# A change to a kernel

A Trainium2 kernel in raw Bass. Each change is traced through the code before it is run; then its result is given, and at the end why.

## The inputs

From the reference program:

~~~python
kernel_name = 'mk_conv_seq_d2_conv_nhwc384_r4_8acd6d'
~~~

The reference program's inputs, by name, type and shape:

~~~text
x: float32 [16, 16, 16, 96]
L0_conv_n1_g: float32 [96]
L0_conv_n1_b: float32 [96]
L0_conv_w_in: float32 [96, 192]
L0_conv_b_in: float32 [192]
L0_conv_k_conv: float32 [3, 3, 1, 192]
L0_conv_on_g: float32 [192]
L0_conv_on_b: float32 [192]
L0_conv_w_out: float32 [192, 96]
L0_conv_b_out: float32 [96]
L0_conv_n2_g: float32 [96]
L0_conv_n2_b: float32 [96]
L0_conv_w1: float32 [96, 384]
L0_conv_b1: float32 [384]
L0_conv_w2: float32 [384, 96]
L0_conv_b2: float32 [96]
L1_conv_norm1_scale: float32 [96]
L1_conv_norm1_bias: float32 [96]
L1_conv_Wu: float32 [96, 96]
L1_conv_bu: float32 [96]
L1_conv_Wg: float32 [96, 96]
L1_conv_bg: float32 [96]
L1_conv_A: float32 [96, 96]
L1_conv_norm2_scale: float32 [96]
L1_conv_norm2_bias: float32 [96]
L1_conv_mlp_w1: float32 [96, 384]
L1_conv_mlp_b1: float32 [384]
L1_conv_mlp_w2: float32 [384, 96]
L1_conv_mlp_b2: float32 [96]
~~~

## The kernel

This version passes the check below. Parts that the changes do not touch are left out, as marked.

~~~python
from contextlib import ExitStack
import concourse.bass as bass
from concourse import mybir
F32 = mybir.dt.float32
F32R = mybir.dt.float32r
ALU = mybir.AluOpType
ACT = mybir.ActivationFunctionType
IMAGES, SIDE, D = 16, 16, 96
INNER, HIDDEN, STEPS = 2 * D, 4 * D, 8
DECAY, GAIN = 0.6, 0.4
P = 128
TOKENS = SIDE * SIDE
TILES = IMAGES // 2
TILE = 2 * TOKENS
CHUNKS = TILE // P
HB = INNER - P
HJ = HIDDEN // P
ROW = SIDE + 1
IMG = ROW * ROW
LEAD = ROW + 1
TAPS = [(dy, dx) for dy in (-1, 0, 1) for dx in (-1, 0, 1)]
EPS0, EPS1 = 1e-5, 1e-6
COLS = (["n1_g", "n1_b", "b_inA", "b_inB"] + [f"kA{t}" for t in range(9)] + [f"kB{t}" for t in range(9)]
# ... lines 24 to 27 left out
W1 = {"Wu": (0, 96), "Wg": (96, 192), "A": (192, 288), "m1": (288, 672), "m2": (672, 960)}
def tile_known(t):
    return not isinstance(t, int) or 0 <= t < TILES
def is_last(t):
    return isinstance(t, int) and t == TILES - 1
def wait(engine, sem, count):
    if not isinstance(count, int) or count > 0:
        engine.wait_ge(sem, count)
def build(nc, x, cols_d, rows_d, w0_d, w1_d, mix_d, ident_d, out):
    x_d = x.rearrange("(t i p) f -> t p i f", i=2, p=P)
    out_d = out.rearrange("(t i p) f -> t p i f", i=2, p=P)
    with ExitStack() as ctx:
        def sb(name, cols, dt=F32, rows=P):
            return ctx.enter_context(nc.sbuf_tensor(name, [rows, cols], dt))
        def sem(name):
            return ctx.enter_context(nc.semaphore(name))
        bank = [ctx.enter_context(nc.psum_tensor(f"bank{b}", [P, 512], F32)) for b in range(8)]
# ... lines 45 to 47 left out
        w1 = sb("w1", 960)
        mix = sb("mix", 2 * TOKENS)
        ident = sb("ident", P)
        ones = sb("ones", P)
        onbA, onbB = sb("onbA", P), sb("onbB", P)
        wi_f, w1_f, m1_f, w3_f = sb("wi_f", 384), sb("w1_f", 384), sb("m1_f", 384), sb("w3_f", 288)
        wi_h, w1_h, m1_h, w3_h = (sb(n, c, F32R) for n, c in (("wi_h", 384), ("w1_h", 384), ("m1_h", 384), ("w3_h", 288)))
        wi_l, w1_l, m1_l, w3_l = (sb(n, c, F32R) for n, c in (("wi_l", 384), ("w1_l", 384), ("m1_l", 384), ("w3_l", 288)))
        woA_f, woB_f = sb("woA_f", D), sb("woB_f", D)
        woA, woB0, woB1 = sb("woA", D), sb("woB0", D), sb("woB1", D)
        a_i, a_half, wuT = sb("a_i", D), sb("a_half", D), sb("wuT", D)
        bias = sb("bias", 16)
        brow = sb("brow", D)
        B = {n: bias[:, k:k + 1] for k, n in enumerate(
            ["inA", "inB", "b1_0", "b1_1", "b1_2", "m1_0", "m1_1", "m1_2", "u", "u_neg_half", "g_half", "v_half"])}
        def col(name, n=P):
            k = COLS.index(name)
            return cols[0:n, k:k + 1]
        x_all = sb("x_all", TILES * CHUNKS * D)
        st1, mv1, rs1, ng1 = sb("st1", 24), sb("mv1", 8), sb("rs1", 4), sb("ng1", 4)
        st2, mv2, rs2, ng2 = sb("st2", 24), sb("mv2", 8), sb("rs2", 4), sb("ng2", 4)
        stm, mvm, rsm = sb("stm", 24), sb("mvm", 8), sb("rsm", 4)
        st3, mv3, rs3 = sb("st3", 24), sb("mv3", 8), sb("rs3", 4)
        st4, mv4, rs4, ng4 = sb("st4", 24), sb("mv4", 8), sb("rs4", 4), sb("ng4", 4)
# ... lines 72 to 76 left out
        SPAN_A, SPAN_B = LEAD + 2 * IMG + LEAD, LEAD + IMG + LEAD
        pA, pB = sb("pA", SPAN_A), sb("pB", SPAN_B)
        cA, cB = sb("cA", (2 * SIDE + 1) * SIDE), sb("cB", TOKENS)
        local = sb("local", 2 * 2 * INNER)
        mixed = sb("mixed", 2 * 2 * INNER)
        mcA, mcB = sb("mcA", TILE), sb("mcB", TOKENS)
        xb, x2 = sb("xb", CHUNKS * D), sb("x2", CHUNKS * D)
        hid = sb("hid", HJ * TILE)
        th, nu, vh, q, h8 = (sb(n, TILE) for n in ("th", "nu", "vh", "q", "h8"))
        x4, x4b, y = sb("x4", CHUNKS * D), sb("x4b", CHUNKS * D), sb("y", CHUNKS * D)
        hid1 = sb("hid1", HJ * TILE)
        s = {n: sem(n) for n in (
            "cols_loaded", "ident_loaded", "rows_loaded", "w0_loaded", "w0_loaded2", "mix_loaded", "w1_loaded", "ones_set", "pads_zero", "prep", "prep_psum",
            "x_loaded", "bn1_step", "mv1_ready", "ln1_step", "xn1_ready", "trx_done", "x1_split", "x1_lo",
            "p_psum", "p_ready", "tap0_done", "conv_step", "cT_done", "local_ready", "mix_done", "mixed_ready",
            "bnm_step", "mvm_ready", "lnm_step", "mtr_done", "mc_ready", "wout_done", "xb_ready", "x2_ready",
            "bn2_step", "mv2_ready", "ln2_step", "xn2_ready", "x2b_ready", "tr2_done", "x2_split", "x2_lo",
            "hid_psum", "gelu_done", "w2_done", "x3_ready",
            "bn3_step", "mv3_ready", "ln3_step", "xn3_ready", "tr3_done", "x3_split", "x3_lo", "ugv_psum",
            "ugv_ready", "bits_set", "seeded", "step_done", "q_ready", "h8_ready", "trh_done", "x4_ready",
            "bn4_step", "mv4_ready", "ln4_step", "xn4_ready", "x4b_ready", "tr4_done", "x4_split", "x4_lo",
            "hid1_psum", "gelu1_done", "m2_done", "y_ready", "y_stored")}
        block = ctx.enter_context(nc.Block())
        def x_tile(t):
            return x_all[:, bass.ts(t, CHUNKS * D)]
        def half(h):
            return slice(h * TOKENS, (h + 1) * TOKENS)
        def rec(k, h):
            return bank[REC_BANK[2 * h + k % 2]][0:D, 0:TOKENS]
# ... lines 106 to 119 left out
        def vgu_bank(t):
            return (2, 3, T_BANK) if isinstance(t, int) and t == 0 else M1_BANK
        def tap_views(k):
            dy, dx = TAPS[k]
            at = LEAD + dy * ROW + dx
            shifted = (pA[:, at:at + (2 * SIDE + 1) * ROW], pB[:, at:at + SIDE * ROW])
            return [(acc[:, :].rearrange("c (r w) -> c r w", w=SIDE),
                     src.rearrange("c (r w) -> c r w", w=ROW)[:, :, 0:SIDE])
                    for acc, src in zip((cA, cB), shifted)]
        @block.sync
        def _(sp):
            sp.dma_start(x_tile(0).rearrange("p (i f) -> p i f", i=2), x_d[0]).then_inc(s["x_loaded"], 16)
            sp.dma_start(w0[:, 0:W0_EARLY], w0_d[:, 0:W0_EARLY]).then_inc(s["w0_loaded"], 16)
            sp.dma_start(w0[:, W0_EARLY:], w0_d[:, W0_EARLY:]).then_inc(s["w0_loaded2"], 16)
            def load_x(t):
                sp.wait_ge(s["x_loaded"], 16 * t)
                sp.dma_start(x_tile(t).rearrange("p (i f) -> p i f", i=2), x_d[t]).then_inc(s["x_loaded"], 16)
            load_x(1)
            sp.dma_start(mix[:, :].rearrange("p (k n) -> p k n", k=2),
                         mix_d.rearrange("(k p) n -> p k n", p=P)).then_inc(s["mix_loaded"], 16)
            load_x(2)
            sp.dma_start(w1[:, :], w1_d).then_inc(s["w1_loaded"], 16)
            for t in range(3, TILES):
                load_x(t)
# ... lines 144 to 149 left out
        def _(pool):
            pool.memset(ones[:, :], 1.0).then_inc(s["ones_set"], 1)
            for constant, value in ((power, -0.5), (minus, -1.0), (eps0, EPS0), (eps1, EPS1)):
                pool.memset(constant[:, :], value).then_inc(s["ones_set"], 1)
            for zeroed in (pA, pB, woB0, woB1):
                pool.memset(zeroed[:, :], 0.0).then_inc(s["pads_zero"], 1)
            pool.wait_ge(s["ones_set"], 5)
            def split_low(lo, v, hi):
                return pool.tensor_tensor(lo[0:D, :], v[0:D, :], hi[0:D, :].bitcast(F32), ALU.subtract)
            def inverse_std(rs, mv, eps, step, done):
                pool.tensor_tensor(rs[:, :], mv[:, 1:8:2], eps[:, :], ALU.add).then_inc(step, 1)
                pool.wait_ge(step, done + 1)
                pool.tensor_tensor(rs[:, :], rs[:, :], power[:, :], ALU.pow).then_inc(step, 1)
            def minus_mean(ng, mv, step):
                pool.tensor_tensor(ng[:, :], mv[:, 0:8:2], minus[:, :], ALU.mult).then_inc(step, 1)
            def normalize(xn, v, ng, rs, ready):
                for k in range(CHUNKS):
                    pool.tensor_scalar(xn[:, k * D:(k + 1) * D], v[:, k * D:(k + 1) * D], ng[:, k:k + 1],
                                       rs[:, k:k + 1], ALU.add, ALU.mult).then_inc(ready, 1)
            def add_row(res, v, row, ready):
                pool.tensor_tensor(res.rearrange("p (k c) -> p k c", c=D),
                                   v.rearrange("p (k c) -> p k c", c=D),
                                   row.unsqueeze(1).broadcast_to([P, CHUNKS, D]), ALU.add).then_inc(ready, 1)
            def body0(i):
                n, f, c, m, g = i + 2, i + 1, i, i - 1, i - 2
                if tile_known(f):
                    pool.wait_ge(s["x1_split"], 2 * f + 2)
                    wait(pool, s["p_psum"], 2 * f)
                    split_low(xl1, xc1, xh1).then_inc(s["x1_lo"], 1)
                if tile_known(g):
                    add_row(x_tile(g), x2[:, :], rows[:, D:2 * D], s["x2b_ready"])
                if tile_known(n):
                    pool.wait_ge(s["mv1_ready"], 4 * n + 4)
                    wait(pool, s["xn1_ready"], 4 * n)
                    minus_mean(ng1, mv1, s["ln1_step"])
                    inverse_std(rs1, mv1, eps0, s["ln1_step"], 4 * n + 1)
                    pool.wait_ge(s["ln1_step"], 4 * n + 3)
                    pool.tensor_tensor(ng1[:, :], ng1[:, :], rs1[:, :], ALU.mult).then_inc(s["ln1_step"], 1)
                if tile_known(g):
                    pool.wait_ge(s["x2_split"], 2 * g + 2)
                    wait(pool, s["hid_psum"], 3 * g)
                    split_low(xl2, xc2, xh2).then_inc(s["x2_lo"], 1)
                if tile_known(m):
                    pool.wait_ge(s["mvm_ready"], 4 * m + 4)
                    inverse_std(rsm, mvm, eps0, s["lnm_step"], 2 * m)
                    pool.wait_ge(s["mv2_ready"], 4 * m + 4)
                    minus_mean(ng2, mv2, s["ln2_step"])
                    inverse_std(rs2, mv2, eps0, s["ln2_step"], 3 * m + 1)
                    wait(pool, s["tr2_done"], m)
                    pool.wait_ge(s["ln2_step"], 3 * m + 3)
                if tile_known(c):
                    pool.wait_ge(s["x_loaded"], 16 * c + 16)
                    if isinstance(i, int) and i == 0:
                        pool.wait_ge(s["prep"], PREP_BROW)
                    wait(pool, s["x2_ready"], 4 * c)
                    add_row(xb[:, :], x_tile(c), brow[:, :], s["xb_ready"])
                if tile_known(m):
                    normalize(xn2, x2, ng2, rs2, s["xn2_ready"])
            def ln3_std(n):
                if tile_known(n):
                    pool.wait_ge(s["mv3_ready"], 4 * n + 4)
                    wait(pool, s["xn3_ready"], 4 * n)
                    inverse_std(rs3, mv3, eps1, s["ln3_step"], 2 * n)
            def ln3_low(f):
                if tile_known(f):
                    pool.wait_ge(s["x3_split"], 2 * f + 2)
                    wait(pool, s["ugv_psum"], 3 * f)
                    split_low(xl3, xc3, xh3).then_inc(s["x3_lo"], 1)
            def head(i):
                if i == TILES - 2:
                    ln3_std(0)
                if i == TILES - 1:
                    ln3_low(0)
                    ln3_std(1)
            def turn():
                body0(TILES + 1)
                ln3_low(1)
                ln3_std(2)
# ... lines 228 to 242 left out
            run(pool, body0, body1, turn, head)
        @block.scalar
        def _(act):
            act.dma_start(cols[:, :], cols_d).then_inc(s["cols_loaded"], 16)
            act.dma_start(ident[:, :], ident_d).then_inc(s["ident_loaded"], 16)
            act.dma_start(rows[:, :], rows_d.broadcast_to([P, 3 * D])).then_inc(s["rows_loaded"], 16)
            def split_high(xc, xh, src, done):
                act.activation(xc, src, ACT.Copy).then_inc(done, 1)
                act.activation(xh, src, ACT.Copy).then_inc(done, 1)
            def gelu0(g, banks):
                wait(act, s["w2_done"], g)
                for j in range(HJ):
                    act.wait_ge(s["hid_psum"], 3 * g + j + 1)
                    act.activation(hid[:, j * TILE:(j + 1) * TILE], bank[banks[j]][:, :], ACT.Gelu,
                                   bias=B[f"b1_{j}"]).then_inc(s["gelu_done"], 1)
            def split3(f):
                if tile_known(f):
                    act.wait_ge(s["tr3_done"], f + 1)
                    wait(act, s["x3_lo"], f)
                    wait(act, s["ugv_psum"], 3 * f)
                    split_high(xc3[0:D, :], xh3[0:D, :], bank[T_BANK][0:D, :], s["x3_split"])
            def normalize1(n):
                if not tile_known(n):
                    return
                act.wait_ge(s["ln1_step"], 4 * n + 4)
                act.wait_ge(s["x_loaded"], 16 * n + 16)
                wait(act, s["trx_done"], n)
                xt = x_tile(n)
                for k in range(CHUNKS):
                    act.activation(xn1[:, k * D:(k + 1) * D], xt[:, k * D:(k + 1) * D], ACT.Identity,
                                   bias=ng1[:, k:k + 1], scale=rs1[:, k:k + 1]).then_inc(s["xn1_ready"], 1)
            def padded_images(f):
                if not tile_known(f):
                    return
                act.wait_ge(s["p_psum"], 2 * f + 2)
                if isinstance(f, int) and f == 0:
                    act.wait_ge(s["pads_zero"], 4)
                    act.wait_ge(s["prep"], PREP_BIAS0)
                padded = (pA[:, LEAD:LEAD + 2 * IMG].rearrange("c (i r w) -> c i r w", i=2, w=ROW),
                          pB[:, LEAD:LEAD + IMG].rearrange("c (i r w) -> c i r w", i=1, w=ROW))
                for grp, psum in enumerate((bank[2][:, :], bank[3][:, 0:TOKENS])):
                    wait(act, s["conv_step"], 16 * f + grp - 1)
                    act.activation(padded[grp][:, :, 0:SIDE, 0:SIDE],
                                   psum.rearrange("c (i r w) -> c i r w", r=SIDE, w=SIDE),
                                   ACT.Identity, bias=B[("inA", "inB")[grp]]).then_inc(s["p_ready"], 1)
                for grp, (acc, src) in enumerate(tap_views(0)):
                    wait(act, s["cT_done"], 2 * f + grp - 1)
                    act.wait_ge(s["p_ready"], 2 * f + 1 + grp)
                    act.activation(acc, src, ACT.Copy, scale=col(("kA0", "kB0")[grp]))\
                       .then_inc(s["tap0_done"], 1)
            def body0(i):
                n, f, m, g = i + 2, i + 1, i - 1, i - 2
                if tile_known(m):
                    for k in range(2):
                        if k == 0:
                            act.wait_ge(s["cT_done"], 2 * m + 2)
                            wait(act, s["mix_done"], 2 * m)
                        act.activation(local[:, k * 384:(k + 1) * 384], bank[4 + k][:, 0:384],
                                       ACT.Copy).then_inc(s["local_ready"], 1)
                if isinstance(i, int) and i == TILES:
                    split3(0)
                if tile_known(f):
                    act.wait_ge(s["trx_done"], f + 1)
                    wait(act, s["x1_lo"], f)
                    wait(act, s["p_psum"], 2 * f)
                    split_high(xc1[0:D, :].rearrange("c (i p a) -> c i a p", i=2, a=2),
                               xh1[0:D, :].rearrange("c (i p a) -> c i a p", i=2, a=2),
                               bank[0][0:D, :].rearrange("c (i a p) -> c i a p", i=2, a=2), s["x1_split"])
                if tile_known(m):
                    wait(act, s["mtr_done"], m)
                    wait(act, s["mvm_ready"], 4 * m)
                    for a in range(2):
                        act.wait_ge(s["mix_done"], 2 * m + a + 1)
                        act.activation(mixed[:, a * 384:(a + 1) * 384], bank[4 + a][:, 0:384],
                                       ACT.Copy).then_inc(s["mixed_ready"], 1)
                if tile_known(g):
                    act.wait_ge(s["tr2_done"], g + 1)
                    wait(act, s["x2_lo"], g)
                    wait(act, s["hid_psum"], 3 * g)
                    split_high(xc2[0:D, :], xh2[0:D, :], bank[1][0:D, :], s["x2_split"])
                if tile_known(m):
                    act.wait_ge(s["mtr_done"], m + 1)
                    wait(act, s["wout_done"], m)
                    act.activation(mcA[:, :], bank[4][:, :], ACT.Copy).then_inc(s["mc_ready"], 1)
                    act.activation(mcB[:, :], bank[5][:, 0:TOKENS], ACT.Copy).then_inc(s["mc_ready"], 1)
                first_w_in = isinstance(i, int) and i == -1
                if first_w_in:
                    padded_images(f)
                else:
                    normalize1(n)
                if isinstance(i, int) and i == TILES:
                    evac_ugv(0)
                    for k in range(2):
                        act.wait_ge(s["bits_set"], 2 * k + 2)
                        seed(0, k)
                if tile_known(g) and not is_last(g):
                    gelu0(g, (6, 7, 6))
                if not first_w_in:
                    padded_images(f)
                else:
                    normalize1(n)
            def evac_ugv(c):
                v_bank, g_bank, u_bank = vgu_bank(c)
                act.wait_ge(s["ugv_psum"], 3 * c + 1)
                wait(act, s["seeded"], 14 * c)
                act.activation(vh[0:D, :], bank[v_bank][0:D, :], ACT.Identity,
                               bias=B["v_half"][0:D]).then_inc(s["ugv_ready"], 1)
                act.wait_ge(s["ugv_psum"], 3 * c + 2)
                wait(act, s["q_ready"], QS * c)
                act.activation(th[0:D, :], bank[g_bank][0:D, :], ACT.Tanh, bias=B["g_half"][0:D],
                               scale=0.5).then_inc(s["ugv_ready"], 1)
                act.wait_ge(s["ugv_psum"], 3 * c + 3)
                wait(act, s["h8_ready"], c)
                act.activation(nu[0:D, :], bank[u_bank][0:D, :], ACT.Identity, bias=B["u_neg_half"][0:D],
                               scale=-0.5).then_inc(s["ugv_ready"], 1)
                act.wait_ge(s["ugv_ready"], 3 * c + 1)
            def seed(c, k):
                if tile_known(c):
                    for h in range(2):
                        if k != 1:
                            wait(act, s["q_ready"], QS * c + (2 * k - 2 + h if k else h - 1))
                        act.activation(rec(k, h), vh[0:D, half(h)], ACT.Copy).then_inc(s["seeded"], 1)
            def turn():
                seed(0, 2)
                seed(0, 3)
                body0(TILES + 1)
                seed(0, 4)
                split3(1)
                seed(0, 5)
                seed(0, 6)
                gelu0(TILES - 1, M1_BANK)
                act.preload_act_table(ACT.Gelu_apprx_tanh)
            def body1(i):
                f, c, m, g = i + 1, i, i - 1, i - 2
                def gelu(j):
                    if tile_known(g):
                        if j == 0:
                            wait(act, s["m2_done"], g)
                        act.wait_ge(s["hid1_psum"], 3 * g + j + 1)
                        act.activation(hid1[:, j * TILE:(j + 1) * TILE], bank[M1_BANK[j]][:, :],
                                       ACT.Gelu_apprx_tanh, bias=B[f"m1_{j}"]).then_inc(s["gelu1_done"], 1)
# ... lines 384 to 404 left out
        def _(dve):
            def stats(st, mv, chunk, step, ready, t, between):
                for k in range(CHUNKS):
                    dve.bn_stats(st[:, 6 * k:6 * k + 6], chunk(k)).then_inc(step, 1)
                between(0)
                dve.wait_ge(step, 4 * t + 4)
                between(1)
                for k in range(CHUNKS):
                    dve.bn_aggr(mv[:, 2 * k:2 * k + 2], st[:, 6 * k:6 * k + 6]).then_inc(ready, 1)
            count = [0]
            def prep(instruction):
                count[0] += 1
                instruction.then_inc(s["prep"], 1)
                return count[0]
            def prep_now():
                return count[0]
            def split_weight(v, hi, lo, width, done):
                dve.wait_ge(s["prep"], done)
                high = prep(dve.tensor_copy(hi[0:D, 0:width], v[0:D, 0:width]))
                dve.wait_ge(s["prep"], high)
                return prep(dve.tensor_tensor(lo[0:D, 0:width], v[0:D, 0:width],
                                              hi[0:D, 0:width].bitcast(F32), ALU.subtract))
            def w0s(name, n=P):
                return w0[0:n, W0[name][0]:W0[name][1]]
            def w1s(name, n=P):
                return w1[0:n, W1[name][0]:W1[name][1]]
            def scaled(res, v, factor, scale2=None):
                return prep(dve.tensor_scalar(res, v, factor, scale2, ALU.mult, ALU.bypass if scale2 is None else ALU.mult))
            def setup_w_in():
                dve.wait_ge(s["cols_loaded"], 16)
                dve.wait_ge(s["w0_loaded"], 16)
                done = scaled(wi_f[0:D, :], w0s("w_in", D), col("n1_g", D))
                done = split_weight(wi_f, wi_h, wi_l, 384, done)
                assert done == PREP_WIN
            def setup0():
                dve.wait_ge(s["ones_set"], 1)
                scaled(onbA[:, :], ones[:, :], col("on_bA"))
                scaled(onbB[:, :], ones[:, :], col("on_bB"))
                scaled(woA_f[:, :], w0s("w_outA"), col("on_gA"))
                done = scaled(woB_f[:, :], w0s("w_outB"), col("on_gB"))
                assert done == PREP_WOUT
                dve.wait_ge(s["prep_psum"], 1)
                for k, name in enumerate(("inA", "inB", "b1_0", "b1_1", "b1_2")):
                    done = prep(dve.tensor_tensor(B[name], bank[4][:, k:k + 1],
                                                  col({"inA": "b_inA", "inB": "b_inB"}.get(name, name)), ALU.add))
                assert done == PREP_BIAS0
                dve.wait_ge(s["prep_psum"], 2)
                dve.wait_ge(s["rows_loaded"], 16)
                done = prep(dve.tensor_tensor(brow[:, :], bank[5][:, 0:D], rows[:, 0:D], ALU.add))
                assert done == PREP_BROW
                dve.wait_ge(s["prep_psum"], 3)
                dve.wait_ge(s["pads_zero"], 4)
                for res, v, lo, hi in ((woA, woA_f, 0, P), (woB0, woB_f, 0, HB), (woB1, woB_f, HB, P)):
                    done = prep(dve.scalar_tensor_tensor(out=res[lo:hi, :], in0=bank[6][lo:hi, 0:D],
# ... lines 459 to 464 left out
            def setup1():
                dve.wait_ge(s["w1_loaded"], 16)
                prep(dve.tensor_tensor(a_i[0:D, :], w1s("A", D), ident[0:D, 0:D], ALU.subtract))
                done = scaled(a_half[0:D, :], w1s("A", D), 0.5)
                dve.wait_ge(s["prep_psum"], 4)
                done = prep(dve.tensor_copy(wuT[0:D, :], bank[7][0:D, 0:D]))
                assert done == PREP_WUT
                dve.wait_ge(s["prep_psum"], 5)
                bu = prep(dve.tensor_tensor(B["u"][0:D], bank[6][0:D, 0:1], col("bu", D), ALU.add))
                assert bu == PREP_BU
                prep(dve.tensor_tensor(B["g_half"][0:D], bank[6][0:D, 1:2], col("bg", D), ALU.add))
                for j in range(HJ):
                    prep(dve.tensor_tensor(B[f"m1_{j}"], bank[6][:, 2 + j:3 + j], col(f"m1_{j}"), ALU.add))
                assert prep_now() == PREP_BG + HJ
            def setup2():
                dve.wait_ge(s["prep"], PREP_BG)
                scaled(B["u_neg_half"][0:D], B["u"][0:D], -0.5)
                scaled(B["g_half"][0:D], B["g_half"][0:D], 0.5)
                scaled(w3_f[0:D, 0:2 * D], w1[0:D, 0:2 * D], col("s3", D))
                dve.wait_ge(s["prep_psum"], 6)
                done = scaled(w3_f[0:D, 2 * D:3 * D], bank[7][0:D, P:P + D], col("s3", D), 0.5)
                split_weight(w3_f, w3_h, w3_l, 3 * D, done)
                scaled(B["v_half"][0:D], bank[7][0:D, 2 * P:2 * P + 1], 0.5)
                done = scaled(m1_f[0:D, :], w1s("m1", D), col("s4", D))
                done = split_weight(m1_f, m1_h, m1_l, 384, done)
                assert done == PREP_ALL
            def residual3(e, psum):
                dve.wait_ge(s["x2b_ready"], e + 1)
                dve.wait_ge(s["w2_done"], e + 1)
                dve.tensor_tensor(x_tile(e), psum[:, 0:384], x_tile(e), ALU.add).then_inc(s["x3_ready"], 1)
            def normalize(xn, v, mv, rs, ready):
                for k in range(CHUNKS):
                    dve.tensor_scalar(xn[:, k * D:(k + 1) * D], v[:, k * D:(k + 1) * D],
                                      mv[:, 2 * k:2 * k + 1], rs[:, k:k + 1],
                                      ALU.subtract, ALU.mult).then_inc(ready, 1)
            def ln3_stats(n, between=lambda h: None):
                dve.wait_ge(s["x3_ready"], n + 1)
                wait(dve, s["ln3_step"], 2 * n)
                wait(dve, s["xn3_ready"], 4 * n)
                xt = x_tile(n)
                stats(st3, mv3, lambda k: xt[:, k * D:(k + 1) * D], s["bn3_step"], s["mv3_ready"], n, between)
            def ln3_normalize(n):
                if tile_known(n):
                    dve.wait_ge(s["ln3_step"], 2 * n + 2)
                    wait(dve, s["tr3_done"], n)
                    normalize(xn3, x_tile(n), mv3, rs3, s["xn3_ready"])
            def head(i):
                if i == TILES - 2:
                    ln3_stats(0)
                if i == TILES - 1:
                    ln3_normalize(0)
                    ln3_stats(1)
            def body0(i):
                n, c, m, e = i + 2, i, i - 1, i - 3
                def tap(k, groups=(0, 1)):
                    if not tile_known(c):
                        return
                    for grp in groups:
                        acc, src = tap_views(k)[grp]
                        if k == 1:
                            dve.wait_ge(s["tap0_done"], 2 * c + 1 + grp)
                        else:
                            dve.wait_ge(s["conv_step"], 16 * c + 2 * k - 3 + grp)
                        dve.scalar_tensor_tensor(out=acc, in0=src, scalar=col(f"k{'AB'[grp]}{k}"), in1=acc,
                                                 op0=ALU.mult, op1=ALU.add).then_inc(s["conv_step"], 1)
                if isinstance(i, int) and i == -1:
                    setup_w_in()
                if isinstance(i, int) and i == 2:
                    setup2()
                if tile_known(n):
                    dve.wait_ge(s["x_loaded"], 16 * n + 16)
                    wait(dve, s["ln1_step"], 4 * n)
                    xt = x_tile(n)
                    stats(st1, mv1, lambda k: xt[:, k * D:(k + 1) * D], s["bn1_step"], s["mv1_ready"], n,
                          between=lambda grp: tap(1, [grp]))
                else:
                    tap(1)
                if isinstance(i, int) and i == -1:
# ... lines 543 to 561 left out
                if tile_known(m):
# ... lines 563 to 567 left out
                    for k in range(CHUNKS):
                        dve.scalar_tensor_tensor(out=x2[:, k * D:(k + 1) * D], in0=bank[1][:, k * D:(k + 1) * D],
                                                 scalar=rsm[:, k:k + 1], in1=xb[:, k * D:(k + 1) * D],
                                                 op0=ALU.mult, op1=ALU.add).then_inc(s["x2_ready"], 1)
                    tap(8, [0])
                    wait(dve, s["ln2_step"], 3 * m)
# ... lines 574 to 578 left out
            def step(c, k, halves=(0, 1)):
                if tile_known(c):
                    for h in halves:
                        dve.wait_ge(s["step_done"], 14 * c + 2 * k + h + 1)
                        dve.scalar_tensor_tensor(out=q[0:D, half(h)], in0=th[0:D, half(h)], scalar=1.0,
                                                 in1=rec(k, h), op0=ALU.add, op1=ALU.mult)\
                           .then_inc(s["q_ready"], 1)
            def first_q(c):
                dve.wait_ge(s["ugv_ready"], 3 * c + 3)
                dve.scalar_tensor_tensor(out=q[0:D, :], in0=th[0:D, :], scalar=1.0, in1=nu[0:D, :],
                                         op0=ALU.add, op1=ALU.mult).then_inc(s["q_ready"], 1)
            def last_h(c):
                wait(dve, s["trh_done"], c)
                dve.wait_ge(s["q_ready"], QS * c + QS)
                dve.scalar_tensor_tensor(out=h8[0:D, :], in0=nu[0:D, :], scalar=-2.0, in1=q[0:D, :],
                                         op0=ALU.mult, op1=ALU.add).then_inc(s["h8_ready"], 1)
            def turn():
                first_q(0)
                for k in range(3):
                    step(0, k)
                residual3(TILES - 2, bank[7])
                step(0, 3)
                step(0, 4)
                ln3_stats(2, between=lambda h: step(0, 5, [h]))
                step(0, 6)
                last_h(0)
                residual3(TILES - 1, bank[T_BANK])
                ln3_normalize(2)
# ... lines 607 to 649 left out
        def _(pe):
            def wc0(name, lo=0, hi=None, n=P):
                a, b = W0[name]
                return w0[0:n, a + lo:b if hi is None else a + hi]
            def wc1(name, lo=0, hi=None, n=P):
                a, b = W1[name]
                return w1[0:n, a + lo:b if hi is None else a + hi]
            def setup_bias():
                pe.wait_ge(s["cols_loaded"], 16)
                pe.wait_ge(s["w0_loaded"], 16)
                pe.matmul(bank[4][:, 0:1], wc0("w_in", 0, 128, D), col("n1_b", D), start=True, stop=True)
                pe.matmul(bank[4][:, 1:2], wc0("w_in", 128, 256, D), col("n1_b", D), start=True, stop=False)
                pe.matmul(bank[4][:, 1:2], wc0("w_in", 256, 384, D), col("n1_b", D), start=False, stop=True)
                pe.wait_ge(s["w0_loaded2"], 16)
                for j in range(HJ):
                    last = pe.matmul(bank[4][:, 2 + j:3 + j], wc0("w1", j * P, (j + 1) * P, D), col("n2_b", D),
                                     start=True, stop=True)
                last.then_inc(s["prep_psum"], 1)
            def setup_w_out():
                pe.wait_ge(s["prep"], PREP_WOUT)
                pe.matmul(bank[5][:, 0:D], onbA[:, :], wc0("w_outA"), start=True, stop=False)
                pe.matmul(bank[5][:, 0:D], onbB[0:HB, :], wc0("w_outB", n=HB), start=False, stop=True)\
                  .then_inc(s["prep_psum"], 1)
                pe.matmul(bank[6][:, 0:D], ones[:, :], woA_f[:, :], start=True, stop=False)
                pe.matmul(bank[6][:, 0:D], ones[0:HB, :], woB_f[0:HB, :], start=False, stop=True)\
                  .then_inc(s["prep_psum"], 1)
            def setup1():
                pe.wait_ge(s["w1_loaded"], 16)
                pe.transpose(bank[7][0:D, 0:D], wc1("Wu", n=D), ident[0:D, 0:D]).then_inc(s["prep_psum"], 1)
                pe.matmul(bank[6][0:D, 0:1], wc1("Wu", n=D), col("c3", D), start=True, stop=True)
                pe.matmul(bank[6][0:D, 1:2], wc1("Wg", n=D), col("c3", D), start=True, stop=True)
                for j in range(HJ):
                    last = pe.matmul(bank[6][:, 2 + j:3 + j], wc1("m1", j * P, (j + 1) * P, D), col("c4", D),
                                     start=True, stop=True)
                last.then_inc(s["prep_psum"], 1)
            def setup2():
                pe.wait_ge(s["prep"], PREP_BU)
                pe.matmul(bank[7][0:D, P:P + D], wuT[0:D, :], a_i[0:D, :], start=True, stop=True)
                pe.matmul(bank[7][0:D, 2 * P:2 * P + 1], a_i[0:D, :], B["u"][0:D], start=True, stop=True)\
                  .then_inc(s["prep_psum"], 1)
            def transposes(dst, src, done):
                for k in range(CHUNKS):
                    last = pe.transpose(dst[0:D, k * P:(k + 1) * P], src[:, k * D:(k + 1) * D], ident[:, :])
                last.then_inc(done, 1)
            def three_passes(dst, wh, wl, xh, xl, first=True, last=True):
                pe.matmul(dst, wh, xh, start=first, stop=False)
                pe.matmul(dst, wh, xl, start=False, stop=False)
                return pe.matmul(dst, wl, xh, start=False, stop=last)
            def mlp1(g, j, psum):
                if j == 0:
                    pe.wait_ge(s["x2_lo"], g + 1)
                    pe.wait_ge(s["x2_split"], 2 * g + 2)
                    wait(pe, s["gelu_done"], 3 * g)
                w = slice(P * j, P * (j + 1))
                three_passes(psum[:, :], w1_h[0:D, w], w1_l[0:D, w], xh2[0:D, :], xl2[0:D, :])\
                    .then_inc(s["hid_psum"], 1)
            def mlp2(e, j, psum):
                pe.wait_ge(s["gelu_done"], 3 * e + max(j + 1, 2))
                for k in range(CHUNKS):
                    last = pe.matmul(psum[:, k * D:(k + 1) * D],
                                     hid[:, j * TILE + k * P:j * TILE + (k + 1) * P],
                                     wc0("w2", j * D, (j + 1) * D), start=(j == 0 and k == 0),
                                     stop=(j == HJ - 1), skip_group_check=True)
                if j == HJ - 1:
                    last.then_inc(s["w2_done"], 1)
            def ln3_transposes(f):
                pe.wait_ge(s["xn3_ready"], 4 * f + 4)
                if isinstance(f, int) and f == 1:
                    pe.wait_ge(s["ugv_ready"], 3)
                else:
                    wait(pe, s["x4_ready"], f - 1)
                transposes(bank[T_BANK], xn3, s["tr3_done"])
            def ugv(f, k):
                if k == 0:
                    pe.wait_ge(s["x3_lo"], f + 1)
                    pe.wait_ge(s["x3_split"], 2 * f + 2)
                    if isinstance(f, int) and f == 0:
                        pe.wait_ge(s["p_ready"], 2 * TILES)
                    else:
                        wait(pe, s["y_ready"], f - 2)
                w = slice((2, 1, 0)[k] * D, ((2, 1, 0)[k] + 1) * D)
                three_passes(bank[vgu_bank(f)[k]][0:D, :], w3_h[0:D, w], w3_l[0:D, w],
                             xh3[0:D, :], xl3[0:D, :]).then_inc(s["ugv_psum"], 1)
            def ln2_transposes(g):
                pe.wait_ge(s["xn2_ready"], 4 * g + 4)
                pe.wait_ge(s["x2_ready"], 4 * g + 4)
                transposes(bank[1], xn2, s["tr2_done"])
            def set_bits():
                for k in range(2):
                    if k == 0:
                        pe.wait_ge(s["mc_ready"], 2 * TILES)
                    else:
                        pe.wait_ge(s["ugv_ready"], 2)
                    for h in range(2):
                        pe.matmul(rec(k, h), a_half[0:D, :], xc1[0:D, half(h)], start=True, stop=True)\
                          .then_inc(s["bits_set"], 1)
            def rec_step(c, k):
                if tile_known(c):
                    for h in range(2):
                        pe.wait_ge(s["seeded"], 14 * c + 2 * k + h + 1)
                        pe.wait_ge(s["q_ready"], QS * c + max(2 * k + h, 1))
                        pe.matmul(rec(k, h), a_half[0:D, :], q[0:D, half(h)], start=False, stop=True,
                                  skip_group_check=True).then_inc(s["step_done"], 1)
            def body0(i):
# ... lines 754 to 784 left out
                if tile_known(m):
                    pe.wait_ge(s["local_ready"], 2 * m + 2)
                    if isinstance(i, int) and i == 1:
                        pe.wait_ge(s["mix_loaded"], 16)
                    for a in range(2):
                        for k in range(2):
# ... lines 791 to 812 left out
                if tile_known(f):
                    pe.wait_ge(s["x1_lo"], f + 1)
                    pe.wait_ge(s["x1_split"], 2 * f + 2)
                    if isinstance(i, int) and i == -1:
                        pe.wait_ge(s["prep"], PREP_WIN)
                    wait(pe, s["p_ready"], 2 * f)
                    three_passes(bank[2][:, :], wi_h[0:D, 0:P], wi_l[0:D, 0:P], xh1[0:D, :], xl1[0:D, :])\
# ... lines 820 to 832 left out
                                  start=True, stop=False)
                        last = pe.matmul(bank[1][:, k * D:(k + 1) * D], mcB[:, a * P:(a + 1) * P],
                                         (woB0, woB1)[im][:, :], start=False, stop=True)
                    last.then_inc(s["wout_done"], 1)
                if isinstance(i, int) and i == TILES:
                    set_bits()
                if tile_known(g) and not is_last(g):
                    if isinstance(i, int) and i == 2:
                        pe.wait_ge(s["prep"], PREP_ALL)
                    mlp1(g, 0, bank[6])
                    wait(pe, s["x3_ready"], g)
                    mlp1(g, 1, bank[7])
                    pe.wait_ge(s["gelu_done"], 3 * g + 1)
                    mlp1(g, 2, bank[6])
            def turn():
                last = TILES - 1
                rec_step(0, 0)
                mlp2(last - 1, 0, bank[7])
                rec_step(0, 1)
# ... lines 852 to 867 left out
                for k in range(3):
                    ugv(1, k)
            def ln4_transposes(m):
                pe.wait_ge(s["xn4_ready"], 4 * m + 4)
                pe.wait_ge(s["x4_ready"], m + 1)
                if tile_known(m + 2):
                    pe.wait_ge(s["x3_split"], 2 * (m + 2) + 2)
                transposes(bank[T_BANK], xn4, s["tr4_done"])
            def body1(i):
                f, c, m, g = i + 1, i, i - 1, i - 2
                def m1(j):
                    if tile_known(g):
                        if j == 0:
                            pe.wait_ge(s["x4_lo"], g + 1)
                            pe.wait_ge(s["x4_split"], 2 * g + 2)
                        if tile_known(c):
                            pe.wait_ge(s["ugv_ready"], 3 * c + j + 1)
                        elif j == 0:
                            pe.wait_ge(s["y_ready"], g)
                        w = slice(P * j, P * (j + 1))
                        three_passes(bank[M1_BANK[j]][:, :], m1_h[0:D, w], m1_l[0:D, w], xh4[0:D, :], xl4[0:D, :])\
                            .then_inc(s["hid1_psum"], 1)
                def m2(j):
                    if tile_known(g):
                        pe.wait_ge(s["gelu1_done"], 3 * g + j + 1)
                        for k in range(CHUNKS):
                            last = pe.matmul(bank[V_BANK][:, k * D:(k + 1) * D],
                                             hid1[:, j * TILE + k * P:j * TILE + (k + 1) * P],
                                             wc1("m2", j * D, (j + 1) * D), start=(j == 0 and k == 0),
                                             stop=(j == HJ - 1), skip_group_check=True)
                        if j == HJ - 1:
                            last.then_inc(s["m2_done"], 1)
# ... lines 900 to 907 left out
                                            ident[0:D, 0:D])
                    last.then_inc(s["trh_done"], 1)
                m1(0)
                m1(1)
                rec_step(c, 0)
                m1(2)
                rec_step(c, 1)
                if tile_known(f):
                    ln3_transposes(f)
                if is_last(m):
                    ln4_transposes(m)
                m2(0)
                rec_step(c, 2)
                m2(1)
                rec_step(c, 3)
                m2(2)
                rec_step(c, 4)
                if tile_known(m) and not is_last(m):
                    ln4_transposes(m)
                rec_step(c, 5)
                if tile_known(f):
                    ugv(f, 0)
                rec_step(c, 6)
                if tile_known(f):
                    ugv(f, 1)
                    ugv(f, 2)
            run(pe, body0, body1, turn)
QS = 2 * STEPS - 1
T_BANK = 0
V_BANK = 6
M1_BANK = (V_BANK, 7, 1)
REC_BANK = (4, 2, 5, 3)
PREP_WIN = 3
PREP_WOUT = 7
PREP_BIAS0 = 12
PREP_BROW = 13
PREP_WOC = 16
PREP_W1 = 19
PREP_WUT = 22
PREP_BU = 23
PREP_BG = 24
PREP_ALL = 37
VECTORS = {
    "n1_g": "L0_conv_n1_g", "n1_b": "L0_conv_n1_b", "n2_g": "L0_conv_n2_g", "n2_b": "L0_conv_n2_b",
    "s3": "L1_conv_norm1_scale", "c3": "L1_conv_norm1_bias", "bu": "L1_conv_bu", "bg": "L1_conv_bg",
    "s4": "L1_conv_norm2_scale", "c4": "L1_conv_norm2_bias"}
def kernel(**inputs):
    import numpy as np
    import concourse.bacc as bacc
    from concourse.bass_utils import run_bass_kernel_spmd
    a = {k: np.asarray(v) for k, v in inputs.items()}
    cols = np.zeros((P, len(COLS)), np.float32)
    def put(name, v):
        cols[:len(v), COLS.index(name)] = v
    def put_inner(name, v):
        k = {"k": lambda g: name.replace("?", g)}["k"]
        put(k("A"), v[:P])
        put(k("B"), np.concatenate([v[P:], v[P:]]))
    for name, source in VECTORS.items():
# ... lines 967 to 985 left out
    w1 = np.zeros((P, 960), np.float32)
# ... lines 987 to 999 left out
    args = [nc.dram_tensor(f"in_{n}", v.shape, F32, kind="ExternalInput").ap() for n, v in arrays.items()]
    out = nc.dram_tensor("out", (IMAGES * P, 2 * D), F32, kind="ExternalOutput").ap()
# ... lines 1002 to 1005 left out
~~~

## The check

Each version is built for the chip and then run in the instruction-level simulator with its race detector on. The run must end, and the outputs must be finite and agree with the reference within bounds. A version can fail by a data race, a semaphore race, a deadlock, NaN or inf, wrong values, a read of memory that it has not written, or a refusal by the build. The simulator fills memory that was never written with NaN and refuses most reads of bytes that still belong to an earlier tile.

## Change 1, to the kernel above

~~~diff
--- before.py
+++ after.py
@@ -55,11 +55,11 @@
         wi_l, w1_l, m1_l, w3_l = (sb(n, c, F32R) for n, c in (("wi_l", 384), ("w1_l", 384), ("m1_l", 384), ("w3_l", 288)))
         woA_f, woB_f = sb("woA_f", D), sb("woB_f", D)
         woA, woB0, woB1 = sb("woA", D), sb("woB0", D), sb("woB1", D)
-        a_i, a_half, wuT = sb("a_i", D), sb("a_half", D), sb("wuT", D)
+        a_i, a_half, wuT, wuai = sb("a_i", D), sb("a_half", D), sb("wuT", D), sb("wuai", D)
         bias = sb("bias", 16)
         brow = sb("brow", D)
         B = {n: bias[:, k:k + 1] for k, n in enumerate(
-            ["inA", "inB", "b1_0", "b1_1", "b1_2", "m1_0", "m1_1", "m1_2", "u", "u_neg_half", "g_half", "v_half"])}
+            ["inA", "inB", "b1_0", "b1_1", "b1_2", "m1_0", "m1_1", "m1_2", "u", "g", "u_neg_half", "g_half", "v_half"])}
         def col(name, n=P):
             k = COLS.index(name)
             return cols[0:n, k:k + 1]
@@ -86,7 +86,7 @@
         x4, x4b, y = sb("x4", CHUNKS * D), sb("x4b", CHUNKS * D), sb("y", CHUNKS * D)
         hid1 = sb("hid1", HJ * TILE)
         s = {n: sem(n) for n in (
-            "cols_loaded", "ident_loaded", "rows_loaded", "w0_loaded", "w0_loaded2", "mix_loaded", "w1_loaded", "ones_set", "pads_zero", "prep", "prep_psum",
+            "cols_loaded", "ident_loaded", "rows_loaded", "w0_loaded", "w0_loaded2", "mix_loaded", "w1_loaded", "ones_set", "pads_zero", "prep", "prep_psum", "prep_high", "prep_low",
             "x_loaded", "bn1_step", "mv1_ready", "ln1_step", "xn1_ready", "trx_done", "x1_split", "x1_lo",
             "p_psum", "p_ready", "tap0_done", "conv_step", "cT_done", "local_ready", "mix_done", "mixed_ready",
             "bnm_step", "mvm_ready", "lnm_step", "mtr_done", "mc_ready", "wout_done", "xb_ready", "x2_ready",
@@ -170,6 +170,11 @@
                 pool.tensor_tensor(res.rearrange("p (k c) -> p k c", c=D),
                                    v.rearrange("p (k c) -> p k c", c=D),
                                    row.unsqueeze(1).broadcast_to([P, CHUNKS, D]), ALU.add).then_inc(ready, 1)
+            def setup2():
+                for count, low, v, high in ((8, w3_l, w3_f, w3_h), (9, m1_l, m1_f, m1_h)):
+                    pool.wait_ge(s["prep_high"], count)
+                    pool.tensor_tensor(low[0:D, :], v[0:D, :], high[0:D, :].bitcast(F32), ALU.subtract)\
+                        .then_inc(s["prep_low"], 1)
             def body0(i):
                 n, f, c, m, g = i + 2, i + 1, i, i - 1, i - 2
                 if tile_known(f):
@@ -192,6 +197,8 @@
                 if tile_known(m):
                     pool.wait_ge(s["mvm_ready"], 4 * m + 4)
                     inverse_std(rsm, mvm, eps0, s["lnm_step"], 2 * m)
+                    if isinstance(i, int) and i == 1:
+                        setup2()
                     pool.wait_ge(s["mv2_ready"], 4 * m + 4)
                     minus_mean(ng2, mv2, s["ln2_step"])
                     inverse_std(rs2, mv2, eps0, s["ln2_step"], 3 * m + 1)
@@ -249,6 +256,25 @@
             def split_high(xc, xh, src, done):
                 act.activation(xc, src, ACT.Copy).then_inc(done, 1)
                 act.activation(xh, src, ACT.Copy).then_inc(done, 1)
+            def setup2():
+                act.wait_ge(s["prep"], PREP_BG)
+                for name, source, scale in (("u_neg_half", "u", -0.5), ("g_half", "g", 0.5)):
+                    act.activation(B[name][0:D], B[source][0:D], ACT.Copy, scale=scale).then_inc(s["prep_high"], 1)
+                act.wait_ge(s["w1_loaded"], 16)
+                act.wait_ge(s["prep_psum"], 6)
+                act.activation(B["v_half"][0:D], bank[7][0:D, 2 * P:2 * P + 1], ACT.Copy, scale=0.5)\
+                   .then_inc(s["prep_high"], 1)
+                act.activation(w3_f[0:D, 0:2 * D], w1[0:D, 0:2 * D], ACT.Copy, scale=col("s3", D))\
+                   .then_inc(s["prep_high"], 1)
+                act.activation(wuai[0:D, :], bank[7][0:D, P:P + D], ACT.Copy, scale=0.5).then_inc(s["prep_high"], 1)
+                act.activation(m1_f[0:D, :], w1[0:D, W1["m1"][0]:W1["m1"][1]], ACT.Copy, scale=col("s4", D))\
+                   .then_inc(s["prep_high"], 1)
+                act.wait_ge(s["prep_high"], 5)
+                act.activation(w3_f[0:D, 2 * D:3 * D], wuai[0:D, :], ACT.Copy, scale=col("s3", D))\
+                   .then_inc(s["prep_high"], 1)
+                act.wait_ge(s["prep_high"], 7)
+                act.activation(w3_h[0:D, :], w3_f[0:D, :], ACT.Copy).then_inc(s["prep_high"], 1)
+                act.activation(m1_h[0:D, :], m1_f[0:D, :], ACT.Copy).then_inc(s["prep_high"], 1)
             def gelu0(g, banks):
                 wait(act, s["w2_done"], g)
                 for j in range(HJ):
@@ -330,6 +356,8 @@
                     padded_images(f)
                 else:
                     normalize1(n)
+                if isinstance(i, int) and i == 1:
+                    setup2()
                 if isinstance(i, int) and i == TILES:
                     evac_ugv(0)
                     for k in range(2):
@@ -472,22 +500,10 @@
                 dve.wait_ge(s["prep_psum"], 5)
                 bu = prep(dve.tensor_tensor(B["u"][0:D], bank[6][0:D, 0:1], col("bu", D), ALU.add))
                 assert bu == PREP_BU
-                prep(dve.tensor_tensor(B["g_half"][0:D], bank[6][0:D, 1:2], col("bg", D), ALU.add))
+                prep(dve.tensor_tensor(B["g"][0:D], bank[6][0:D, 1:2], col("bg", D), ALU.add))
                 for j in range(HJ):
                     prep(dve.tensor_tensor(B[f"m1_{j}"], bank[6][:, 2 + j:3 + j], col(f"m1_{j}"), ALU.add))
-                assert prep_now() == PREP_BG + HJ
-            def setup2():
-                dve.wait_ge(s["prep"], PREP_BG)
-                scaled(B["u_neg_half"][0:D], B["u"][0:D], -0.5)
-                scaled(B["g_half"][0:D], B["g_half"][0:D], 0.5)
-                scaled(w3_f[0:D, 0:2 * D], w1[0:D, 0:2 * D], col("s3", D))
-                dve.wait_ge(s["prep_psum"], 6)
-                done = scaled(w3_f[0:D, 2 * D:3 * D], bank[7][0:D, P:P + D], col("s3", D), 0.5)
-                split_weight(w3_f, w3_h, w3_l, 3 * D, done)
-                scaled(B["v_half"][0:D], bank[7][0:D, 2 * P:2 * P + 1], 0.5)
-                done = scaled(m1_f[0:D, :], w1s("m1", D), col("s4", D))
-                done = split_weight(m1_f, m1_h, m1_l, 384, done)
-                assert done == PREP_ALL
+                assert prep_now() == PREP_ALL
             def residual3(e, psum):
                 dve.wait_ge(s["x2b_ready"], e + 1)
                 dve.wait_ge(s["w2_done"], e + 1)
@@ -529,8 +545,6 @@
                                                  op0=ALU.mult, op1=ALU.add).then_inc(s["conv_step"], 1)
                 if isinstance(i, int) and i == -1:
                     setup_w_in()
-                if isinstance(i, int) and i == 2:
-                    setup2()
                 if tile_known(n):
                     dve.wait_ge(s["x_loaded"], 16 * n + 16)
                     wait(dve, s["ln1_step"], 4 * n)
@@ -839,6 +853,8 @@
                 if tile_known(g) and not is_last(g):
                     if isinstance(i, int) and i == 2:
                         pe.wait_ge(s["prep"], PREP_ALL)
+                        pe.wait_ge(s["prep_high"], 9)
+                        pe.wait_ge(s["prep_low"], 2)
                     mlp1(g, 0, bank[6])
                     wait(pe, s["x3_ready"], g)
                     mlp1(g, 1, bank[7])
@@ -914,12 +930,12 @@
                 rec_step(c, 1)
                 if tile_known(f):
                     ln3_transposes(f)
-                if is_last(m):
-                    ln4_transposes(m)
                 m2(0)
                 rec_step(c, 2)
                 m2(1)
                 rec_step(c, 3)
+                if is_last(m):
+                    ln4_transposes(m)
                 m2(2)
                 rec_step(c, 4)
                 if tile_known(m) and not is_last(m):
@@ -946,7 +962,7 @@
 PREP_WUT = 22
 PREP_BU = 23
 PREP_BG = 24
-PREP_ALL = 37
+PREP_ALL = PREP_BG + HJ
 VECTORS = {
     "n1_g": "L0_conv_n1_g", "n1_b": "L0_conv_n1_b", "n2_g": "L0_conv_n2_g", "n2_b": "L0_conv_n2_b",
     "s3": "L1_conv_norm1_scale", "c3": "L1_conv_norm1_bias", "bu": "L1_conv_bu", "bg": "L1_conv_bg",
~~~

### Trace

1. The hunks in order.
   - SBUF gains `wuai` ([128, 96] F32, 384 B per partition). `B` gains the name "g" before "u_neg_half".
   - Semaphores `prep_high` and `prep_low` are new.
   - Pool gains `setup2`, which writes `w3_l` and `m1_l`. It is called at i == 1 after `inverse_std(rsm...)`.
   - ACT gains `setup2`: nine activations over `B`, `w3_f`, `wuai`, `m1_f`, `w3_h` and `m1_h`, reading bank 7. It is called at i == 1 between the two choices of `normalize1` and `padded_images`.
   - DVE writes `B["g"]` where it wrote `B["g_half"]`. Its `setup2` and the call at i == 2 go away.
   - PE waits additionally on `prep_high` 9 and `prep_low` 2 at i == 2.
   - PE `ln4_transposes(m)` for the last m moves from before `m2(0)` to after `rec_step(c, 3)`.
   - `PREP_ALL` becomes `PREP_BG + HJ`.

2. Counts of `prep`. HJ = 384/128 = 3. `setup1` starts from PREP_W1 = 19: `a_i` 20, `a_half` 21, `wuT` 22, `u` 23, `g` 24, three `m1_j` 25 to 27. `PREP_ALL` = 24 + 3 = 27, so `assert prep_now() == PREP_ALL` holds. The old ten extra increments made 37, which agrees with the old constant. The PE wait for 27 can be met.

3. Bias columns. `B` now has 13 names in a tile of 16 columns. All views come from one enumeration, so no two names share a column. `g_half` is written only by ACT, from `B["g"]`, which is `prep` 24; ACT waits `PREP_BG` = 24 first. `u` is `prep` 23. Both sources are written.

4. ACT `prep_high` by hand: `u_neg_half` 1, `g_half` 2, `v_half` 3, `w3_f[:, 0:192]` 4, `wuai` 5, `m1_f` 6. Then the wait for 5, `w3_f[:, 192:288]` 7, the wait for 7, `w3_h` 8, `m1_h` 9. Can the wait for 5 be met by the sixth increment while `wuai` is unfinished? The Trainium skill's PSUM page calls the ScalarE queue strict FIFO and says that engine-attached updates fire on completion. All increments come from this one engine, so value 5 stands for the first five. `w3_h` reads entries 4 and 7, and `m1_h` reads entry 6; both are behind the wait for 7. Each same-engine read of fresh data has its wait.

5. Pool side. It waits 8 before reading `w3_f` and `w3_h`, and 9 before reading `m1_f` and `m1_h`. Widths are 288 for `w3_*` and 384 for `m1_*`, with full slices on 96 partitions; `w3_f` is fully written by 192 + 96 columns. All operands are SBUF, so the ban on GpSimd touching PSUM is respected. The F32R output has the form of `split_low`, and ACT writing F32R has the form of `split_high`. A column as `scale` with Copy is the form of tap 0.

6. Inputs of ACT `setup2`. `w1` has its own wait, `w1_loaded` 16. `col("s3")` and `col("s4")` come from `cols`. DVE waits `cols_loaded` in `setup_w_in` before any prep increment, so `prep` 24 carries that order. Bank 7 columns 128:224 and 256 are written by PE `setup2`, whose last matmul raises `prep_psum` to 6, and ACT waits for 6.

7. Bank conflicts. DVE reads bank 7 only for `wuT`, `prep` 22, before ACT's wait for 24. DVE may still read bank 6 for `m1_j` while ACT reads bank 7; those are different banks. PE next writes bank 7 by the printed `mlp1(g, 1, bank[7])` at i == 2, after `prep_high` 9. Its write of bank 6 is after `prep` 27. Both close.

8. Consumers of the results. PE reads `w3_h`, `w3_l`, `m1_h` and `m1_l` after its two new waits. ACT `evac_ugv` reads `v_half`, `g_half` and `u_neg_half`, entries 1 to 3, behind its own wait for 7. The `m1_j` biases (25 to 27) are read by ACT after `hid1_psum`, which PE raises long after waiting `prep` 27. The removed DVE block held waits on its own `prep` and on `prep_psum` 6. The printed later DVE reads of bank 7 wait `w2_done`, so they do not need those waits.

9. Does Pool waiting for ACT at i == 1 make a cycle? Before `setup2`, ACT needs `x1_lo` 2 for f = 2 and `ln1_step` 16 for n = 3. Pool issues all of those before its `setup2`. ACT also needs `mixed` and `mc` work, driven by PE and DVE. DVE at i = 1 makes x2 of tile 0 from `xb_ready` 1, issued by Pool at i = 0, and `lnm_step` 2, issued just before Pool's `setup2`. DVE `mv2` work needs `ln2_step` 0. None of it needs Pool past `setup2`.

10. Does ACT waiting for `prep` 24 and `prep_psum` 6 make a cycle? ACT now holds `padded_images(2)` behind these. The old DVE `setup2` stood at the head of body0(2) with the counts continuing from 27, so DVE `setup1` lies in body0(1) or earlier. There the taps of tile 1 need only `padded_images(1)`, issued at i = 0. PE at i = 1 waits `p_ready` 4 for f = 2, also already produced, and `x1_lo` 3. The place of PE `setup1` and `setup2` is in lines left out. If it is in body0(1) or at the head of body0(2), PE reaches it without tile 2's padded images. No printed line closes a loop.

11. The moved transposes. They run at i = 8, m = 7, g = 6, with c = 8 and f = 9 outside the tiles, so `rec_step` issues nothing. New order: m1(0..2), m2(0), m2(1), `ln4_transposes(7)`, m2(2). The function waits `xn4_ready` 32 and `x4_ready` 8 and writes bank 0. m2 writes bank 6, so the banks do not meet. Could the new order deadlock? m2(0) and m2(1) need `gelu1_done` 19 and 20. That would stall only if ACT waits `tr4_done` 8 before its second gelu of tile 6. The ACT order of body1 is left out. m2(2), with `m2_done`, still follows the transposes, so a producer of xn4 cannot newly depend on anything.

12. Space and other resources. 384 B more SBUF is small, and two more semaphores are few. Arithmetic: `wuai` is 0.5 times the product, then times `s3`; the old code multiplied by the same two factors, and 0.5 is exact. `g_half` is still 0.5 times the sum.

13. Weighing. The weight preparation is fully counted: every read of `w3_f`, `m1_f` and `wuai` has a count that covers its writer. The riskiest new access is PE reuse of bank 7 after ACT's reads, closed by `pe.wait_ge(s["prep_high"], 9)`. The remaining risk is a deadlock through the unseen ACT order around `tr4_done`, or through the unseen place of PE `setup2`. Nothing printed shows either, so the forecast is that the version passes.

Verdict before the run: it passes the check (chance of passing: 77 in 100).

### Result

The version passed the check.

## Why change 1 passed

A near version deadlocked:

~~~text
DeadlockException: Deadlock detected!
simulate(): machine quiescent with 12 timeline(s) still parked — deadlock:
  The program has branches, so an instruction said to be still to come may never run.
  Core 0: PL is stuck at I-146 (TensorTensor, kernel.py:176): prep_high (Sem111) is 0 and must be >= 8. Nothing found on this core adds to it.
  Core 0: DVE is stuck at I-1397 (EventSemaphore, just before kernel.py:581): xb_ready (Sem135) is 1 and must be >= 2. PL I-157 (TensorTensor, kernel.py:170) would add 1, but comes 6 instructions after I-146, where PL is stuck; 4 more instructions would add to it.
[cut]
~~~

From that version to this one:

~~~diff
--- before.py
+++ after.py
@@ -357,4 +357,6 @@
                 else:
                     normalize1(n)
+                if isinstance(i, int) and i == 1:
+                    setup2()
                 if isinstance(i, int) and i == TILES:
                     evac_ugv(0)
~~~

The change spreads the weight preparation over ACT and Pool. Pool's `setup2`, called at `i == 1`, waits for `prep_high` 8 and 9, and only ACT's `setup2` adds to that semaphore. The line that could most easily break it is the ACT call, `if isinstance(i, int) and i == 1: setup2()`.

The near version lacks that call. Its message shows Pool parked on `prep_high` at 0, needing 8, with "Nothing found on this core adds to it". DVE then stands at `xb_ready` 1, needing 2, because Pool's `add_row(xb[:, :], ...)` for tile 1 comes after its `setup2` in body0(1).

With the call, ACT makes nine increments: three bias columns, `w3_f` in two parts, `wuai`, `m1_f`, `w3_h`, `m1_h`. The last two are `w3_h` and `m1_h`, so 8 covers `w3_h` and 9 covers `m1_h`. The waits for 5 and 7 guard ACT's reads of its own results; the Trainium skill's PSUM page gives ScalarE a strict FIFO queue and fires engine-attached updates on completion. PE reads the weights behind `pe.wait_ge(s["prep_high"], 9)` and `pe.wait_ge(s["prep_low"], 2)`.

The deciding rule comes from code and message: every wait needs enough increments that can be issued without it. Behaviour on a chip is not run.

The trace in hindsight. The forecast was right. Steps 4 and 9 decided it: step 4 counts ACT's nine increments, and step 9 tests Pool's wait for ACT against what ACT needs first, `x1_lo` 2 and `ln1_step` 16, both issued earlier by Pool.

Step 7 has one false phrase, "DVE reads bank 7 only for `wuT`": `turn` also calls `residual3(TILES - 2, bank[7])`. Step 8 covers those later reads by `w2_done`.

Steps 10 and 11 rested on left-out lines, the place of PE `setup2` and the ACT order around `tr4_done`. The passing run settles both against a deadlock in the simulator.

To carry over. When preparation work moves to another engine behind a new semaphore, check that the producing routine is actually called, count its increments up to each wait, and check that the producer can reach them without anything the waiting engine issues later.
